# A change to a kernel

A Trainium2 kernel in raw Bass. Each change is traced through the code before it is run; then its result is given, and at the end why.

## The inputs

From the reference program:

~~~python
kernel_name = 'mk_adj_preln_d4_adj_r2_574c8e'
~~~

The reference program's inputs, by name, type and shape:

~~~text
x: float32 [4096, 128]
adj: float32 [4096, 4096]
L0_gnn_W: float32 [128, 128]
L0_gnn_a: float32 [64]
L1_gnn_W_self: float32 [128, 128]
L1_gnn_W_neigh: float32 [128, 128]
L2_gnn_W_msg: float32 [128, 128]
L2_gnn_b_msg: float32 [128]
L2_gnn_W_ih: float32 [384, 128]
L2_gnn_W_hh: float32 [384, 128]
L2_gnn_b_ih: float32 [384]
L2_gnn_b_hh: float32 [384]
L3_gnn_embed: float32 [128, 128]
L3_gnn_layer: float32 [256, 128]
L3_gnn_embed_bias: float32 [128]
L3_gnn_layer_bias: float32 [128]
~~~

## The kernel

This version passes the check below. Parts that the changes do not touch are left out, as marked.

~~~python
import concourse.bass as bass
from concourse import mybir
from contextlib import ExitStack
P = 128
N = 4096
D = 128
NT = N // P
TG = 4
NG = NT // TG
GW = TG * P
HEADS = 4
HD = D // HEADS
SPLIT = 1024.0
# ... lines 14 to 17 left out
WIDE_SPREAD = 8.0
PIECE_T = NT // 2
PIECE = PIECE_T * P
NPIECE = 2 * NT
ONE_FP8 = float(0x38)
# ... lines 23 to 28 stand in the diff
OPW = HI + LO
CHUNKS = N // GW
TURNS_START, TURNS_ROWS, TURNS_MASK, TURNS_LOGITS, TURNS_OUT, TURNS_OPERAND = 3, 11, 3, 3, 4, 7
TURNS_HEAD = 4 + TURNS_LOGITS * CHUNKS + 5 + TURNS_OUT * CHUNKS + 1
TURNS_TILE = TURNS_MASK * CHUNKS + HEADS * TURNS_HEAD
# ... lines 34 to 36 left out
UNITS = ((0, 1), (2, 3), (4, 5), (6,), (7,))
# ... lines 38 to 40 left out
M_SELF, M_NEIGH, M_MSG, M_HR, M_HZ, M_HN, M_EMB, M_TOP, M_BOT = range(9)
NM = 9
M_IH = NM
N_RAW = (NM + 3) * D
R_EMB, R_LAY = 0, D
R_COL = 2 * D
N_ROWS = R_COL + 8
W_TOP = 4096.0
def build_graph_stack(nc, x_rows, adj_pieces, proj, consts0, matrices, vectors, p1_rows, out_rows):
    fp32, fp16, u8, u32 = mybir.dt.float32, mybir.dt.float16, mybir.dt.uint8, mybir.dt.uint32
# ... lines 51 to 53 left out
    AX = mybir.AxisListType
    import math
    SCALE = 1.0 / math.sqrt(HD)
    with ExitStack() as ctx:
        def sb(name, shape, dt):
            return ctx.enter_context(nc.sbuf_tensor(name, shape, dt))
        def sem(name):
            return ctx.enter_context(nc.semaphore(name))
        adj = sb("adj", [P, NT, NT, P], u8)
        x = sb("x", [P, NT, D], fp32)
        hs_a = sb("hs_a", [P, NT, 2, D], fp16)
        region_op = sb("region_op", [P, NT * OPW], fp16)
        region_st = sb("region_st", [P, WORK], fp32)
        ident = sb("ident", [P, D], fp32)
        ident16 = sb("ident16", [P, D], fp16)
        rowbuf = sb("rowbuf", [P, TG * HI], fp32)
        hT = sb("hT", [P, GW], fp32)
        w = sb("w", [P, NT, HEADS], fp32)
        deg = sb("deg", [P, NT], fp32)
# ... lines 73 to 75 left out
        rs = sb("rs", [P, NT], fp32)
        small = sb("small", [P, 80 + D + 44], fp32)
# ... lines 78 to 93 left out
        w_ih = take_words(3 * D)
        vec = take_words(N_ROWS)
        w16 = take_words(NM * D).bitcast(fp16).rearrange("p (a m d) -> p a m d", a=2, m=NM)
        scr = take_words(240)
# ... lines 98 to 102 left out
        raw = region_st[:, raw0:raw0 + N_RAW].rearrange("p (m d) -> p m d", d=D)
        magnitude = region_st[:, raw0 + N_RAW:raw0 + N_RAW + NM * D].rearrange("p (m d) -> p m d", d=D)
# ... lines 105 to 114 left out
        junk = w[:].rearrange("p t h -> p (t h)")
        junk8 = junk.bitcast(u8)
        b3e, b3l = vec[:, R_EMB:R_EMB + D], vec[:, R_LAY:R_LAY + D]
        b_msg = vec[:, R_COL:R_COL + 1]
        b_ih, b_hh = vec[:, R_COL + 1:R_COL + 4], vec[:, R_COL + 4:R_COL + 7]
# ... lines 120 to 123 left out
        def tile(v, t):
            return v[:, t * D:(t + 1) * D]
# ... lines 126 to 133 left out
        Z_ONLY, H_ONLY, BOTH = (0, 1), (1, 2), (0, 2)
        def pair(i, part):
            return scr[:, 4 * (i + part[0]):4 * (i + part[1])]
        dve_junk = small[:, 80:208].bitcast(u8)
        STEPS_2 = 59
        y2e, y2l, brz, b_hn = scr[:, 158:159], scr[:, 159:160], scr[:, 160:162], scr[:, 162:163]
        w_scale, w_unscale = scr[:, 172:181], scr[:, 181:190]
# ... lines 141 to 153 stand in the diff
        logits = early[:, 0:N]
        outs = early[:, N:N + HD]
        hT_all = region_st[:, 0:N]
        gen = region_st[:, N:]
        gw, wa = gen[:, 0:2 * D + 2 * HEADS], gen[:, 264:272]
# ... lines 159 to 162 left out
        a16, gxn, wa_wide = hT[:, 0:GW // 2].bitcast(fp16), hT[:, GW // 2:GW // 2 + D], hT[:, GW // 2 + D:GW]
        acc = ctx.enter_context(nc.psum_tensor("acc", [P, 8, GW], fp32))
        agg = acc[:, 0:2, :]
        bank = [acc[:, i, :] for i in range(8)]
        tr16 = bank[2].bitcast(fp16).rearrange("p (a n) -> p a n", a=2)
        S = {n: sem(n) for n in (
# ... lines 169 to 175 stand in the diff
            "msg_full", "msg_ready", "gates_full", "rz_ready", "t_ready", "n_ready", "u_ready", "uT_full",
            "relu_ready", "row16hi_ready", "row16_ready", "ssh_ready", "x3_ready", "h3_tr", "h3T_ready", "emb_full", "top_full", "p1_ready", "p1_out",
            "sqa3_ready", "ssa3_ready", "na3_ready", "tha3_in", "tha3_out", "ssc3_ready", "nz3_ready", "v3_ready", "sse3_ready",
            "ne3_ready", "sse3_half", "ln3_in", "ln3_out", "th3_in", "th3_out",
# ... lines 180 to 186 stand in the diff
        def tile_of(g, t):
            return bass.ds(g * TG + t, 1)
        def group_of(g):
            return bass.ds(g * TG, TG)
        class Steps:
            def __init__(self, eng, s):
                self.eng, self.s, self.base, self.g, self.per, self.k = eng, s, 0, 0, 0, 0
            def loop(self, g, per):
                self.g, self.per, self.k = g, per, 0
            def end(self, trips):
                assert self.k == self.per, (self.k, self.per)
                self.base += trips * self.per
                self.g, self.per, self.k = 0, 0, 0
            def step(self, ins):
                ins.then_inc(self.s, 1)
                self.k += 1
                if not self.per:
                    self.base, self.k = self.base + 1, 0
            def settle(self):
                self.eng.wait_ge(self.s, self.base + self.g * self.per + self.k)
            def link(self, ins):
                self.step(ins)
# ... lines 209 to 221 stand in the diff
            general = sp.value_load(flag, min_val=0, max_val=1)
            with sp.If(general > 0):
                sp.wait_ge(S["c1_in"], 16)
                sp.wait_ge(S["c2_in"], 16)
                sp.dma_start(x[:], x_rows).then_inc(S["gen_in"], 16)
                sp.dma_start(gw, proj).then_inc(S["gen_in"], 16)
                sp.wait_ge(S["gen_in"], 32)
                sp.sem_inc(S["turn"], 1)
                sp.wait_ge(S["turn"], TURN_END)
                sp.dma_start(raw.rearrange("p m d -> p (m d)"), matrices).then_inc(S["gen_in"], 16)
                sp.dma_start(vec, vectors).then_inc(S["gen_in"], 16)
                sp.wait_ge(S["gen_in"], 64)
                sp.sem_inc(S["turn"], 1)
            sp.sem_inc(S["p1_out"], 16)
            with sp.Fori(0, NG) as g:
                sp.wait_ge(S["p1_ready"], g + 1)
                sp.dma_start(p1_rows[:, group_of(g), :], tiles(p1_sb)).then_inc(S["p1_out"], 16)
            sp.wait_ge(S["p1_out"], 16 * NG + 16)
            sp.wait_ge(S["agg_full"], 2 * NG)
            def fetch_p1(u):
                g0, n = UNITS[u][0], len(UNITS[u])
                if u >= 2:
                    sp.wait_ge(S["v3_ready"], (UNITS[u - 2][-1] + 1) * TG)
# ... lines 245 to 247 left out
            def store(t0, t1, count):
                sp.wait_ge(S["x4_ready"], count)
                sp.dma_start(out_rows[:, t0:t1, :], x[:, t0:t1, :]).then_inc(S["out_done"], 16)
# ... lines 251 to 259 left out
            sp.wait_ge(S["out_done"], 16 * (NG + 1))
        @block.vector
        def _(dve):
            v = nc.vector
            me = Steps(dve, S["dve_step"])
            def copy(dst, src):
                return v.tensor_scalar(dst, src, 1.0, None, ALU.mult)
            def anchor():
                v.memset(small[:, 50:51], 0.0)
            def statistics(g):
# ... lines 270 to 278 left out
                v.tensor_scalar(rs[:, group_of(g)].rearrange("p (t a) -> p t a", a=1), mv[:, :, 1:2], EPS_LN,
                                1.0 / SPLIT ** 2, ALU.add, ALU.mult).then_inc(S["ve_ready"], 1)
            def normalised(g, dst, steps=True):
                for t in range(TG):
                    last = v.tensor_scalar(dst(t), x[:, tile_of(g, t), :].rearrange("p a d -> p (a d)"),
                                           mean[:, tile_of(g, t)],
                                           rs[:, tile_of(g, t)], ALU.subtract, ALU.mult)
                    if steps and t < TG - 1:
                        me.step(last)
                return last
# ... lines 289 to 300 stand in the diff
                    dve.wait_ge(S["sq0_ready"], g - EARLY + 1)
                sums_b = sums.rearrange("p (t a) -> p t a", a=1).to_broadcast([P, TG, D])
                v.scalar_tensor_tensor(xn_early[:, g % EARLY, :, :], sums_b, -1.0 / D, rows, ALU.mult,
                                       ALU.add).then_inc(S["xn0_ready"], 1)
            def projected(g):
                dve.wait_ge(S["xp_full"], g + 1)
                for half in range(2):
                    b = bank[2 + g % 2 * 2 + half][:, 0:2 * (D + HEADS)].rearrange("p (t c) -> p t c", c=D + HEADS)
                    t0 = g * TG + 2 * half
                    me.step(copy(w[:, t0:t0 + 2, :], b[:, :, D:D + HEADS]))
                    last = copy(xp[:, t0:t0 + 2, :], b[:, :, 0:D])
# ... lines 312 to 320 stand in the diff
                if g == 0:
                    dve.wait_ge(S["proj_in"], 16)
                    me.step(copy(pwa[:, 0:D], pw[:, 0:D]))
                    me.step(v.tensor_tensor_reduce(out=junk, in0=pw[:, D:2 * D], in1=pw[:, D:2 * D], scale=1.0, scalar=0.0,
                                                   op0=ALU.mult, op1=ALU.add, accum_out=ext[:, 8:9]))
                    dve.wait_ge(S["wa_full"], 1)
# ... lines 327 to 348 stand in the diff
            def weighted(g):
                y = xp[:, g * TG:(g + 1) * TG, :]
                yh = y.rearrange("p t (h d) -> p (t h) d", d=HD)
                wb = w_rs[:, g * TG:(g + 1) * TG, :].rearrange("p t h -> p (t h)")
                wb = wb.rearrange("p (c a) -> p c a", a=1).to_broadcast([P, TG * HEADS, HD])
                v.tensor_tensor(yh, yh, wb, ALU.mult).then_inc(S["y_ready"], 1)
            def operand_low(g):
                dve.wait_ge(S["y_ready"], g + 1)
                dve.wait_ge(S["hi0_ready"], g + 1)
                v.tensor_tensor(op0[:, g * TG:(g + 1) * TG, HI:HI + D], xp[:, g * TG:(g + 1) * TG, :],
                                op0[:, g * TG:(g + 1) * TG, 0:D], ALU.subtract).then_inc(S["op0_ready"], 1)
            weighted(0)
            dve.wait_ge(S["whi_ready"], 1)
            v.tensor_tensor(op0[:, :, HI + D:OPW], w[:], op0[:, :, D:D + HEADS], ALU.subtract).then_inc(S["wlo_ready"], 1)
            for g in range(NG):
# ... lines 364 to 387 stand in the diff
                                        1e-12, None, ALU.max))
                me.link(v.reciprocal(rden, rden))
                num = sums[:, :, 0:D].rearrange("p t (h d) -> p t h d", d=HD)
                rb = rden.rearrange("p (t h a) -> p t h a", h=HEADS, a=1).to_broadcast([P, TG, HEADS, HD])
                v.tensor_tensor(xn.rearrange("p t (h d) -> p t h d", d=HD), num, rb, ALU.mult).then_inc(S["acc_read"], 1)
# ... lines 393 to 398 stand in the diff
            def high_operand(g, count, xnew):
                dve.wait_ge(S["rs_ready"], g + count + 1)
                normalised(g, lambda t: xnew[:, t, :]).then_inc(S["xnew_ready"], 1)
            def low_operand(g, count, xnew, hs):
                dve.wait_ge(S["hi_ready"], g + count + 1)
                dve.wait_ge(S["xnew_ready"], g + count + 1)
# ... lines 405 to 415 stand in the diff
                def row_of(v3, i):
                    return v3[:, bass.ds(i, 1), :].rearrange("p a d -> p (a d)")
                def tile_statistics(i, at, scale):
# ... lines 419 to 425 left out
                    v.tensor_scalar(grs, gmv[:, 1:2], EPS_LN, scale, ALU.add, ALU.mult).then_inc(turn, 1)
                    dve.wait_ge(turn, at + 4)
                    v.tensor_scalar(gxn, row_of(x, i), gmv[:, 0:1], grs, ALU.subtract, ALU.mult).then_inc(turn, 1)
                dve.wait_ge(turn, 2)
                copy(wa, bank[0][:, 0:2 * HEADS]).then_inc(turn, 1)
                with dve.Fori(0, NT) as i:
# ... lines 432 to 436 left out
                    copy(tile(pT, 0), bank[0][:, 0:D]).then_inc(turn, 1)
                    dve.wait_ge(turn, at + 8)
                    copy(hT_all[:, bass.ds(i * D, D)], tile(pT, 0)).then_inc(turn, 1)
                    dve.wait_ge(turn, at + 10)
                    copy(row_of(xp, i), bank[1][:, 0:D]).then_inc(turn, 1)
                with dve.Fori(0, NT) as i:
# ... lines 443 to 451 left out
                    for h in range(HEADS):
                        k = at + (CHUNKS * TURNS_MASK + h * TURNS_HEAD)
                        dve.wait_ge(turn, k)
                        copy(wa_wide, wa[:, h:h + 1].to_broadcast([P, D])).then_inc(turn, 1)
                        dve.wait_ge(turn, k + 1)
                        copy(tile(pT, 0), hT_all[:, bass.ds(i * D, D)]).then_inc(turn, 1)
                        dve.wait_ge(turn, k + 3)
                        copy(s_dst, bank[1][:, 0:1]).then_inc(turn, 1)
                        for c in range(CHUNKS):
# ... lines 461 to 463 left out
                            v.tensor_scalar(lc, bank[2], s_dst, SCALE, ALU.add, ALU.mult).then_inc(turn, 1)
# ... lines 465 to 469 left out
                        v.tensor_reduce(gmax, logits, AX.X, ALU.max).then_inc(turn, 1)
# ... lines 471 to 473 left out
                        v.reciprocal(gden, gden).then_inc(turn, 1)
                        dve.wait_ge(turn, k + 4)
                        v.memset(outs, 0.0).then_inc(turn, 1)
                        for c in range(CHUNKS):
                            kc = k + (5 + c * TURNS_OUT)
                            dve.wait_ge(turn, kc + 1)
                            copy(pT, bank[3]).then_inc(turn, 1)
# ... lines 481 to 485 left out
                with dve.Fori(0, NT) as i:
                    at = i * TURNS_OPERAND + TURN_OPERAND
                    tile_statistics(i, at, 1.0 / SPLIT ** 2)
                    hi = hs_a[:, bass.ds(i, 1), 0, :].rearrange("p a d -> p (a d)")
                    lo = hs_a[:, bass.ds(i, 1), 1, :].rearrange("p a d -> p (a d)")
                    dve.wait_ge(turn, at + 5)
                    v.tensor_scalar(hi, gxn, 0.0, None, ALU.max).then_inc(turn, 1)
# ... lines 493 to 532 stand in the diff
                v.scalar_tensor_tensor(aT16[:, 1, :], src, 1.0 / SPLIT, aT16[:, 0, :], ALU.mult,
                                       ALU.subtract).then_inc(S["aT_ready"], 1)
            with dve.Fori(0, NG) as g:
                me.loop(g, TG + 1 + 2 * TG + 1 + (TG - 1))
# ... lines 537 to 605 left out
            def layer2(a, b, c):
                A, B, E = a is not None, b is not None, c is not None
# ... lines 608 to 618 left out
                part = BOTH if B and E else H_ONLY if B else Z_ONLY
# ... lines 620 to 674 left out
            def layer3(u):
                groups = UNITS[u]
                n, g0, g1 = len(groups), groups[0], groups[-1]
                cols = TG * n
# ... lines 679 to 747 left out
                for t0 in range(0, cols, 2 if last_unit else TG):
                    t1 = t0 + (2 if last_unit else TG)
# ... lines 750 to 763 left out
        def _(pool):
            q = nc.gpsimd
            def power(dst, src, half):
                return q.tensor_tensor(dst, src, half, ALU.pow)
            def fetch(it):
# ... lines 769 to 799 stand in the diff
                for first, per in ((TURN_ROWS, TURNS_ROWS), (TURN_OPERAND, TURNS_OPERAND)):
                    with pool.Fori(0, NT) as i:
                        pool.wait_ge(S["turn"], i * per + (first + 3))
                        power(grs, grs, mhalf[:, 0:1]).then_inc(S["turn"], 1)
                pool.wait_ge(S["turn"], TURN_END + 1)
            with pool.Fori(0, NG) as g:
                inverse_deviation(g, NG)
            def norm_h(g):
                pool.wait_ge(S["ssh_ready"], g + 1)
                power(col4(NE_H), col4(SSH), phalf).then_inc(S["nrmh_ready"], 1)
            def norm_e(g, count):
                pool.wait_ge(S["sqe_ready"], g + count + 1)
                power(col4(NE_E), col4(SSE), phalf).then_inc(S["nrme_ready"], 1)
            def norm_z(g):
                pool.wait_ge(S["sqz_ready"], g + 1)
                power(col4(NE_Z), col4(SSZ), phalf).then_inc(S["nrmz_ready"], 1)
# ... lines 816 to 826 left out
            for u, groups in enumerate(UNITS):
# ... lines 828 to 830 left out
                power(c3(NA3, n), c3(SSA3, n), phalf_wide).then_inc(S["na3_ready"], 1)
                pool.wait_ge(S["ssc3_ready"], u + 1)
                power(c3(NZ3, n), c3(SSC3, n), phalf_wide).then_inc(S["nz3_ready"], 1)
                pool.wait_ge(S["sse3_ready"], u + 1)
                power(c3(NE3, n), c3(SSE3, n), phalf_wide).then_inc(S["ne3_ready"], 1)
        @block.scalar
        def _(act):
            a = nc.scalar
            def square_rows(g):
                act.wait_ge(S["xn0_ready"], g + 1)
                if g >= 2:
                    act.wait_ge(S["sq0_ready"], g - 1)
                for t in range(TG):
                    last = a.activation(tile(square_junk, g % 2 * TG + t), xn_early[:, g % EARLY, t, :], ACT.Square,
                                        accum_out=rs[:, g * TG + t:g * TG + t + 1])
# ... lines 846 to 854 left out
            act.wait_ge(S["shift_ready"], 1)
            wf = w[:].rearrange("p t h -> p (t h)")
            a.activation(wf, wf, ACT.Exp, bias=log_split, scale=SCALE).then_inc(S["w_ready"], 1)
            act.wait_ge(S["w_ready"], 1)
            a.copy(op0[:, :, D:D + HEADS], w[:]).then_inc(S["whi_ready"], 1)
            with act.Fori(0, NG) as g:
                act.wait_ge(S["y_ready"], g + 1)
                a.copy(op0[:, group_of(g), 0:D], xp[:, group_of(g), :]).then_inc(S["hi0_ready"], 1)
# ... lines 863 to 870 left out
            def high_aggregate(g, cnt, square):
# ... lines 872 to 875 left out
                a.activation(aT16[:, 0, :], src, ACT.Copy, scale=1.0 / SPLIT).then_inc(S["aThi_ready"], 1)
# ... lines 877 to 880 left out
            def logarithms(part, n):
                act.wait_ge(S["ln_in"], n)
                a.activation(pair(LNP, part), pair(CL, part), ACT.Ln, bias=1.0)
                a.activation(pair(LNM, part), pair(CL, part), ACT.Ln, bias=1.0, scale=-1.0).then_inc(S["ln_out"], 1)
# ... lines 885 to 887 left out
            act.wait_ge(S["flag_ready"], 1)
            general = act.value_load(flag, min_val=0, max_val=1)
            with act.If(general > 0):
                with act.Fori(0, NT) as i:
                    for h in range(HEADS):
                        k = CHUNKS * TURNS_MASK + h * TURNS_HEAD + 4 + CHUNKS * TURNS_LOGITS + 2
# ... lines 894 to 899 stand in the diff
                high_part(g, NG, tiles(dT), hs_b, ACT.Relu)
            def layer2(s, b, c):
                A, B, E = s is not None, b is not None, c is not None
                if A:
                    if not (isinstance(s, int) and s == 0):
# ... lines 905 to 910 left out
                if A:
                    act.wait_ge(S["msg_full"], s + 1)
                    a.activation(msgT, bank[6], ACT.Relu, bias=b_msg, scale=w_unscale[:, M_MSG:M_MSG + 1]).then_inc(S["msg_ready"], 1)
# ... lines 914 to 916 left out
                if B:
# ... lines 918 to 920 left out
                    square_sums(lambda t: tile(dT, t), col4(SSH), 1.0 / SPLIT).then_inc(S["ssh_ready"], 1)
                if A:
                    act.wait_ge(S["gates_full"], s + 1)
                    a.activation(rT, bank[4], ACT.Sigmoid, bias=brz[:, 0:1], scale=w_unsplit[:, M_HR:M_HR + 1])
                    a.activation(zT, bank[5], ACT.Sigmoid, bias=brz[:, 1:2], scale=w_unsplit[:, M_HZ:M_HZ + 1]).then_inc(S["rz_ready"], 1)
# ... lines 926 to 928 left out
                if A:
                    act.wait_ge(S["t_ready"], s + 1)
                    a.activation(rT, rT, ACT.Tanh, bias=b_ih[:, 2:3]).then_inc(S["n_ready"], 1)
                if B or E:
                    logarithms(BOTH if B and E else H_ONLY if B else Z_ONLY, b + 1 if B else NG + 1)
                if B:
                    act.wait_ge(S["emb_full"], b + 1)
                    square_sums(lambda t: tile(bank[3], t), col4(SSE), w_unsplit[:, M_EMB:M_EMB + 1]).then_inc(S["sqe_ready"], 1)
                    act.wait_ge(S["top_full"], b + 1)
                    act.wait_ge(S["p1_out"], b * 16 + 16)
                    a.activation(p1_sb, bank[4], ACT.Copy, scale=w_unsplit[:, M_TOP:M_TOP + 1]).then_inc(S["p1_ready"], 1)
# ... lines 940 to 958 left out
            def layer3(u):
                groups = UNITS[u]
# ... lines 961 to 972 left out
                for t in range(TG * n):
# ... lines 974 to 976 left out
                    last = a.activation(tile(junk8, t % TG), tile(v_rows, t), ACT.Square,
                                        accum_out=w_ih[:, 8 * SSE3 + t:8 * SSE3 + t + 1])
# ... lines 979 to 983 left out
                a.activation(c3(LNM3, n), c3(CLIP3, n), ACT.Ln, bias=1.0, scale=-1.0).then_inc(S["ln3_out"], 1)
# ... lines 985 to 989 left out
        def _(pe):
            mm = nc.tensor.matmul
            adj8 = adj[:].bitcast(fp8)
# ... lines 993 to 1005 left out
            def early_projection(g):
# ... lines 1007 to 1009 left out
                for t in range(TG):
                    half, s = t // 2, (t % 2) * (D + HEADS)
# ... lines 1012 to 1015 left out
            mm(bank[7][:, 0:HEADS], pw[:, D:2 * D], pw[:, 2 * D:2 * D + HEADS], start=True, stop=True).then_inc(S["wa_full"], 1)
            pe.wait_ge(S["c0_in"], 16)
            for g in range(NG):
                early_transposes(g)
                if g == 1:
                    pe.wait_ge(S["pwa_ready"], 1)
# ... lines 1022 to 1032 stand in the diff
                pe.wait_ge(adj_in[it], 16)
            for g in range(NG):
                pe.wait_ge(S["op0_ready"], g + 1)
                for it in range(FIRST_TILES):
                    if g == 0:
                        tile_is_in(it)
# ... lines 1039 to 1049 stand in the diff
                        last = nc.tensor.transpose(tr16[:, part, t * D:(t + 1) * D], src(part, t), ident16[:])
                return last
            def rows_times(srcT, m, dst):
                for t in range(TG):
                    for part, other in ((0, 0), (0, 1), (1, 0)):
                        last = mm(tile(dst, t), srcT[:, part, t * D:(t + 1) * D], w16[:, other, m, :],
# ... lines 1056 to 1061 left out
            def own_transposes(s):
                c = s % NG
                if s == 0:
                    pe.wait_ge(S["w16_ready"], 1)
                hs = hs_a if s < NG else hs_b
                split_transposes(lambda part, t: hs[:, c * TG + t, part, :]).then_inc(S["pre_tr"], 1)
            def own_self(s):
# ... lines 1069 to 1071 left out
                else:
                    pe.wait_ge(S["w16_ready"], 1)
                rows_times(hT16, M_SELF, bank[4]).then_inc(S["l1_self"], 1)
            def neighbours(s):
# ... lines 1076 to 1104 left out
            def new_transposes(s):
                pe.wait_ge(S["row16_ready"], s - NG + 1)
                split_transposes(lambda part, t: row16[:, part, t, :]).then_inc(S["h3_tr"], 1)
# ... lines 1108 to 1139 left out
            own = {1: {50: own_transposes, 60: own_self}, 2: {62: own_transposes}, 3: {}}
            after = {1: {8: neighbours},
                     2: {1: hidden_gates, 6: message, 11: message_gates},
                     3: {}}
# ... lines 1144 to 1150 stand in the diff
                                       18: (bottom, FOURTH + 1), 19: (bottom, FOURTH + 2)},
                          FOURTH + 4: {28: (norms, FOURTH + 3), 34: (bottom, FOURTH + 3)}}
            def aggregate(s, first, end):
                layer, c = s // NG + 1, s % NG
                hs = hs_b if layer == 2 else hs_a
                if s == THIRD and first == 0:
                    pe.wait_ge(S["t_ready"], NG)
                elif s == FOURTH and first == 0:
                    pe.wait_ge(S["x3_ready"], NG)
                elif s > FOURTH and first == 0:
                    pe.wait_ge(S["aT_ready"], s - 3)
                elif s >= 2 and first == 0:
                    pe.wait_ge(S["aT_ready"], s - 1)
                dst = (bank[BANKS_3[c % 4]] if layer == 3 else agg[:, s % 2, :]).rearrange("p (a b) -> p a b", a=TG)
                for k in range(first, end):
                    jt, part = k // 2, k % 2
                    if k in ball_steps.get(s, {}):
                        step, group = ball_steps[s][k]
# ... lines 1169 to 1197 stand in the diff
                mm(bank[0][:, 0:2 * HEADS], gw[:, D:2 * D], gw[:, 2 * D:2 * D + 2 * HEADS], start=True, stop=True).then_inc(turn, 1)
                with pe.Fori(0, NT) as i:
                    at = i * TURNS_ROWS + TURN_ROWS
                    pe.wait_ge(turn, at + 6)
                    nc.tensor.transpose(bank[0][:, 0:D], gxn, ident[:]).then_inc(turn, 1)
                    pe.wait_ge(turn, at + 9)
                    mm(bank[1][:, 0:D], tile(pT, 0), gw[:, 0:D], start=True, stop=True).then_inc(turn, 1)
                with pe.Fori(0, NT) as i:
# ... lines 1206 to 1211 left out
                    for h in range(HEADS):
# ... lines 1213 to 1216 left out
                        for c in range(CHUNKS):
                            pe.wait_ge(turn, at + (k + 4 + c * TURNS_LOGITS))
                            mm(bank[2], wa_wide, hT_all[:, c * GW:(c + 1) * GW], start=True, stop=True).then_inc(turn, 1)
                        k += 4 + CHUNKS * TURNS_LOGITS + 5
                        for c in range(CHUNKS):
                            pe.wait_ge(turn, at + (k + c * TURNS_OUT))
                            transposes(lambda t: logits[:, (c * TG + t) * P:(c * TG + t + 1) * P], bank[3]).then_inc(turn, 1)
                            pe.wait_ge(turn, at + (k + c * TURNS_OUT + 2))
                            for t in range(TG):
                                last = mm(bank[4][:, 0:HD], tile(pT, t), xp[:, c * TG + t, h * HD:(h + 1) * HD],
# ... lines 1227 to 1235 stand in the diff
            aggregate(SECOND, 0, 40)
            aggregate(THIRD, 0, 11)
            aggregate(FIRST, 36, 40)
            aggregate(THIRD, 11, 26)
            new_transposes(FIRST - 1)
# ... lines 1241 to 1289 left out
~~~

## The check

Each version is built for the chip and then run in the instruction-level simulator with its race detector on. The run must end, and the outputs must be finite and agree with the reference within bounds. A version can fail by a data race, a semaphore race, a deadlock, NaN or inf, wrong values, a read of memory that it has not written, or a refusal by the build. The simulator fills memory that was never written with NaN and refuses most reads of bytes that still belong to an earlier tile.

## Change 1, to the kernel above

~~~diff
--- before.py
+++ after.py
@@ -23,6 +23,8 @@
 WORK = 3 * PIECE
 AHEAD = 12
 EARLY = 3
+PIECES = ((0, 1), (1, 2), (2, 4), (4, 6), (6, 8))
+BATCHES = ((0, 4), (4, 7), (7, 8))
 FIRST_TILES = 4
 HI = D + HEADS + 1
 LO = D + HEADS
@@ -141,13 +143,14 @@
         w_unsplit = scr[:, 190:199]
         ih_scale = scr[:, 208:210]
         mhalf, phalf = small[:, 4:8], small[:, 8:12]
-        mhalf_wide = mhalf[:, 0:1].to_broadcast([P, NT // 2])
         top, topall = small[:, 232:241], small[:, 241:250]
+        floor = scr[:, 199:208]
         ext, extall = small[:, 211:220], small[:, 220:229]
         log_split = small[:, 28:29]
         w_rs = small[:, 80:208].rearrange("p (t h) -> p t h", h=HEADS)
         rden = small[:, 32:48]
         ones_col = small[:, 48:49]
+        ones_row = hT[0:4, 0:P]
         odd, wide = small[:, 208:209], small[:, 209:210]
         flag = small[0:1, 210:211].bitcast(mybir.dt.int32)
         st = small[:, 52:76].rearrange("p (t s) -> p t s", s=6)
@@ -169,7 +172,7 @@
             "proj_in", "c0_in", "c1_in", "c2_in",
             "consts_set", "dve_step", "act_step", "pool_step",
             "ve_ready", "rs_ready", "st_free", "wa_full", "wa_done", "xn0_ready", "tr0_full", "hT0_ready", "xp_full", "xp_read",
-            "sq0_ready", "var0_ready", "rs0_ready", "pwa_ready", "ext_ready", "extall_ready", "spread_ready", "spreadall_ready", "shift_ready", "w_ready", "whi_ready", "wlo_ready", "y_ready", "hi0_ready", "op0_ready",
+            "sq0_ready", "var0_ready", "rs0_ready", "pwa_ready", "ext_ready", "gen_step", "extT_full", "diag_ready", "extall_ready", "spread_ready", "spreadall_ready", "shift_ready", "w_ready", "whi_ready", "wlo_ready", "y_ready", "hi0_ready", "op0_ready",
             "acc_full", "acc_read", "xnew_ready", "hi_ready", "hs_ready",
             "top_ready", "topall_ready", "w16_ready", "odd_ready", "odd_sum", "flag_ready", "turn", "gen_in",
             "pre_tr", "pre_hT", "agg_full", "aThi_ready", "aT_ready", "l1_self", "l1_neigh",
@@ -180,7 +183,7 @@
             "nrmh_ready", "nrme_ready", "nrmz_ready", "sqe_ready", "sqz_ready", "ln_in", "ln_out", "th_in", "th_out", "tha_in", "tha_out",
             "z_ready", "coef_ready", "zs_ready", "bhi_ready", "norms_full", "ssa_ready", "ssc_ready", "p2_full", "v_ready",
             "x4_ready", "out_done")}
-        x_in = [sem(f"x_in{g}") for g in range(NG)]
+        x_in = [sem(f"x_in{i}") for i in range(len(PIECES))]
         p1_in3 = [sem(f"p1_in{u}") for u in range(len(UNITS))]
         adj_in = [sem(f"adj_in{it}") for it in range(NT)]
         block = ctx.enter_context(nc.Block())
@@ -209,13 +212,14 @@
                 self.settle()
         @block.sync
         def _(sp):
-            def fetch_x(g):
-                sp.dma_start(x[:, g * TG:(g + 1) * TG, :], x_rows[:, g * TG:(g + 1) * TG, :]).then_inc(x_in[g], 16)
+            def fetch_x(i):
+                t0, t1 = PIECES[i][0] * TG, PIECES[i][1] * TG
+                sp.dma_start(x[:, t0:t1, :], x_rows[:, t0:t1, :]).then_inc(x_in[i], 16)
             fetch_x(0)
+            sp.dma_start(ident[:], consts0).then_inc(S["c0_in"], 16)
             sp.dma_start(pw, proj).then_inc(S["proj_in"], 16)
-            sp.dma_start(ident[:], consts0).then_inc(S["c0_in"], 16)
-            for g in range(1, NG):
-                fetch_x(g)
+            for i in range(1, len(PIECES)):
+                fetch_x(i)
             sp.dma_start(raw.rearrange("p m d -> p (m d)"), matrices).then_inc(S["c1_in"], 16)
             sp.dma_start(vec, vectors).then_inc(S["c2_in"], 16)
             sp.wait_ge(S["flag_ready"], 1)
@@ -289,12 +293,13 @@
             v.memset(mhalf, -0.5)
             v.memset(ones_col, 1.0)
             v.memset(log_split, math.log(SPLIT))
+            v.memset(ones_row, 1.0)
             me.link(v.memset(phalf, 0.5))
             v.memset(small[:, 49:50], 0.0).then_inc(S["consts_set"], 1)
             def centred(g):
                 sums = mean[:, g * TG:(g + 1) * TG]
                 rows = x[:, g * TG:(g + 1) * TG, :]
-                dve.wait_ge(x_in[g], 16)
+                dve.wait_ge(x_in[[lo <= g < hi for lo, hi in PIECES].index(True)], 16)
                 me.link(v.tensor_reduce(sums, rows, AX.X, ALU.add))
                 if g >= EARLY:
                     dve.wait_ge(S["tr0_full"], g - EARLY + 1)
@@ -312,9 +317,9 @@
                     if half == 0:
                         me.step(last)
                 last.then_inc(S["xp_read"], 1)
-            def variances(half, groups):
-                dve.wait_ge(S["sq0_ready"], groups)
-                cols = rs[:, half * NT // 2:(half + 1) * NT // 2]
+            def variances(i):
+                dve.wait_ge(S["sq0_ready"], BATCHES[i][1])
+                cols = rs[:, BATCHES[i][0] * TG:BATCHES[i][1] * TG]
                 v.tensor_scalar(cols, cols, 1.0 / D, EPS_LN, ALU.mult, ALU.add).then_inc(S["var0_ready"], 1)
             for g in range(NG):
                 centred(g)
@@ -327,22 +332,27 @@
                     me.link(copy(pwa[:, D:D + HEADS], bank[7][:, 0:HEADS]))
                     v.memset(small[:, 50:51], 0.0).then_inc(S["pwa_ready"], 1)
                 if g == 5:
-                    variances(0, NG // 2)
+                    variances(0)
                 if g >= 2:
                     projected(g - 2)
-            variances(1, NG)
+            variances(1)
             projected(NG - 2)
+            variances(2)
             projected(NG - 1)
             dve.wait_ge(S["xp_read"], NG)
-            dve.wait_ge(S["rs0_ready"], 2)
+            dve.wait_ge(S["rs0_ready"], len(BATCHES))
             rs_b = rs[:].rearrange("p (t a) -> p t a", a=1).to_broadcast([P, NT, HEADS])
             me.link(v.tensor_tensor(w[:], w[:], rs_b, ALU.mult))
             v.tensor_reduce(ext[:, 0:4], w[:].rearrange("p t h -> p h t"), AX.X, ALU.max).then_inc(S["ext_ready"], 1)
             me.link(v.tensor_reduce(ext[:, 4:8], w[:].rearrange("p t h -> p h t"), AX.X, ALU.min))
             v.tensor_scalar(ext[:, 4:8], ext[:, 4:8], -1.0, None, ALU.mult).then_inc(S["spread_ready"], 1)
             me.step(v.memset(op0[:, :, D + HEADS:HI], 1.0))
+            dve.wait_ge(S["extT_full"], 1)
+            me.link(v.tensor_reduce(rden[0:4, 0:1], bank[7][0:4, 0:P], AX.X, ALU.max))
+            v.tensor_scalar(rden[0:4, 4:8], ident[0:4, 0:4], rden[0:4, 0:1], None, ALU.mult).then_inc(S["diag_ready"], 1)
             dve.wait_ge(S["extall_ready"], 1)
-            top_b = extall[:, 0:4].rearrange("p (a h) -> p a h", a=1).to_broadcast([P, NT, HEADS])
+            me.step(copy(extall[:, 0:4], bank[7][:, P:P + 4]))
+            top_b = bank[7][:, P:P + 4].rearrange("p (a h) -> p a h", a=1).to_broadcast([P, NT, HEADS])
             v.tensor_tensor(w[:], w[:], top_b, ALU.subtract).then_inc(S["shift_ready"], 1)
             dve.wait_ge(S["w_ready"], 1)
             me.link(v.tensor_tensor(w_rs, w[:], rs_b, ALU.mult))
@@ -364,24 +374,24 @@
                 if g + 1 < NG:
                     weighted(g + 1)
                 operand_low(g)
-            dve.wait_ge(S["spreadall_ready"], 1)
-            me.link(v.tensor_tensor(rden[:, 0:4], extall[:, 0:4], extall[:, 4:8], ALU.add))
-            me.link(v.tensor_reduce(wide, rden[:, 0:4], AX.X, ALU.max))
-            me.link(v.tensor_scalar(wide, wide, WIDE_SPREAD / SCALE, None, ALU.is_gt))
-            me.link(v.tensor_scalar(rden[:, 4:5], extall[:, 8:9], (60000.0 / SPLIT) ** 2 / D, None, ALU.is_gt))
-            me.link(v.tensor_tensor(wide, wide, rden[:, 4:5], ALU.max))
             dve.wait_ge(S["c0_in"], 16)
             me.step(copy(ident16[:], ident[:]))
+            dve.wait_ge(S["c1_in"], 16)
+            me.link(v.tensor_scalar(magnitude.bitcast(u32), raw[:, 0:NM, :].bitcast(u32), 0x7FFFFFFF, None, ALU.bitwise_and))
+            v.tensor_reduce(top, magnitude, AX.X, ALU.max).then_inc(S["top_ready"], 1)
+            def spread_is_wide():
+                dve.wait_ge(S["spreadall_ready"], 1)
+                me.link(v.tensor_tensor(rden[:, 0:4], extall[:, 0:4], extall[:, 4:8], ALU.add))
+                me.link(v.tensor_reduce(wide, rden[:, 0:4], AX.X, ALU.max))
+                me.link(v.tensor_scalar(wide, wide, WIDE_SPREAD / SCALE, None, ALU.is_gt))
+                me.link(v.tensor_scalar(rden[:, 4:5], extall[:, 8:9], (60000.0 / SPLIT) ** 2 / D, None, ALU.is_gt))
+                me.link(v.tensor_tensor(wide, wide, rden[:, 4:5], ALU.max))
             def attend(g, prev):
                 last = isinstance(g, int) and g == NG - 1
                 if prev is not None:
                     low_operand(prev, 0, xn, hs_a)
-                if last:
-                    dve.wait_ge(S["c1_in"], 16)
-                    me.link(v.tensor_scalar(magnitude.bitcast(u32), raw[:, 0:NM, :].bitcast(u32), 0x7FFFFFFF, None, ALU.bitwise_and))
-                    v.tensor_reduce(top, magnitude, AX.X, ALU.max).then_inc(S["top_ready"], 1)
                 dve.wait_ge(S["acc_full"], (g + 1) * TG)
-                sums = acc[:, bass.ds(g % 2 * TG, TG), :] if not isinstance(g, int) else acc[:, g % 2 * TG:(g % 2 + 1) * TG, :]
+                sums = acc[:, TG:2 * TG, :]
                 me.step(v.tensor_scalar(deg[:, group_of(g)].rearrange("p (t a) -> p t a", a=1), sums[:, :, D + HEADS:HI],
                                         1.0, None, ALU.mult))
                 me.link(v.tensor_scalar(rden.rearrange("p (t h) -> p t h", h=HEADS), sums[:, :, D:D + HEADS],
@@ -393,6 +403,11 @@
                 dve.wait_ge(S["acc_read"], g + 1)
                 me.link(v.tensor_tensor(x[:, group_of(g), :], x[:, group_of(g), :], xn, ALU.add))
                 statistics(g)
+                if last:
+                    dve.wait_ge(S["spreadall_ready"], 1)
+                    me.link(v.tensor_reduce(odd, deg[:], AX.X, ALU.min))
+                    me.link(v.tensor_scalar(odd, odd, 0.5, None, ALU.is_lt))
+                    v.tensor_tensor(odd, odd, wide, ALU.max).then_inc(S["odd_ready"], 1)
                 high_operand(g, 0, xn)
                 if last:
                     low_operand(g, 0, xn, hs_a)
@@ -405,11 +420,37 @@
                 v.scalar_tensor_tensor(hs[:, group_of(g), 1, :], xnew, 0.0, hs[:, group_of(g), 0, :],
                                        ALU.max, ALU.subtract).then_inc(S["hs_ready"], 1)
                 dve.wait_ge(S["hs_ready"], g + count + 1)
+            def prepare_weights(me):
+                dve.wait_ge(S["c2_in"], 16)
+                dve.wait_ge(S["topall_ready"], 1)
+                me.link(v.tensor_scalar(floor, topall, 1e-30, 1.0 / W_TOP, ALU.max, ALU.mult))
+                me.link(v.reciprocal(w_scale, floor))
+                for m in range(NM):
+                    me.step(v.tensor_scalar(raw[:, m, :], raw[:, m, :], w_scale[:, m:m + 1], None, ALU.mult))
+                me.settle()
+                me.link(copy(w16[:, 0, :, :], raw[:, 0:NM, :]))
+                me.step(v.tensor_tensor(w16[:, 1, :, :], raw[:, 0:NM, :], w16[:, 0, :, :], ALU.subtract))
+                me.step(v.tensor_scalar(w_unsplit, floor, 1.0 / SPLIT, None, ALU.mult))
+                me.step(copy(w_unscale, floor))
+                me.step(v.tensor_scalar(ih_scale, w_scale[:, M_HR:M_HZ + 1], SPLIT, None, ALU.mult))
+                me.link(v.tensor_scalar(b_hn, w_scale[:, M_HN:M_HN + 1], SPLIT, None, ALU.mult))
+                me.step(v.tensor_tensor(b_hn, b_hn, b_hh[:, 2:3], ALU.mult))
+                me.step(v.tensor_tensor(brz, b_ih[:, 0:2], b_hh[:, 0:2], ALU.add))
+                for i in range(2):
+                    me.step(v.tensor_scalar(tile(w_ih, i), raw[:, M_IH + i, :], ih_scale[:, i:i + 1], None, ALU.mult))
+                me.step(copy(tile(w_ih, 2), raw[:, M_IH + 2, :]))
+                for b, y2 in ((b3e, y2e), (b3l, y2l)):
+                    me.link(v.tensor_tensor_reduce(out=dve_junk[:, 0:D], in0=b, in1=b, scale=1.0, scalar=0.0, op0=ALU.mult,
+                                                   op1=ALU.add, accum_out=y2))
+                v.memset(small[:, 51:52], 0.0).then_inc(S["w16_ready"], 1)
             attend(0, None)
-            with dve.Fori(1, NG - 1) as g:
-                me.loop(g - 1, 4 + 2 * TG + 1 + TG - 1)
+            attend(1, 0)
+            spread_is_wide()
+            prepare_weights(me)
+            with dve.Fori(2, NG - 1) as g:
+                me.loop(g - 2, 4 + 2 * TG + 1 + TG - 1)
                 attend(g, g - 1)
-            me.end(NG - 2)
+            me.end(NG - 3)
             attend(NG - 1, NG - 2)
             def general_attention():
                 turn = S["turn"]
@@ -493,40 +534,16 @@
                     dve.wait_ge(turn, at + 6)
                     v.scalar_tensor_tensor(lo, gxn, 0.0, hi, ALU.max, ALU.subtract).then_inc(turn, 1)
                 dve.wait_ge(turn, TURN_END + 1)
-            me.link(v.tensor_reduce(odd, deg[:], AX.X, ALU.min))
-            me.link(v.tensor_scalar(odd, odd, 0.5, None, ALU.is_lt))
-            v.tensor_tensor(odd, odd, wide, ALU.max).then_inc(S["odd_ready"], 1)
+                prepare_weights(Steps(dve, S["gen_step"]))
             dve.wait_ge(S["odd_sum"], 1)
-            v.tensor_scalar(flag, bank[4][0:1, 0:1], 0.5, None, ALU.is_gt).then_inc(S["flag_ready"], 1)
+            v.tensor_scalar(flag, bank[3][0:1, 0:1], 0.5, None, ALU.is_gt).then_inc(S["flag_ready"], 1)
+            me.link(v.tensor_scalar(deg[:], deg[:], 1.0, None, ALU.max))
+            me.link(v.reciprocal(deg[:], deg[:]))
             dve.wait_ge(S["flag_ready"], 1)
             general = dve.value_load(flag, min_val=0, max_val=1)
             with dve.If(general > 0):
                 general_attention()
-            dve.wait_ge(S["c2_in"], 16)
-            me.step(v.tensor_scalar(deg[:], deg[:], 1.0, None, ALU.max))
-            dve.wait_ge(S["topall_ready"], 1)
-            me.link(v.tensor_scalar(topall, topall, 1e-30, 1.0 / W_TOP, ALU.max, ALU.mult))
-            me.link(v.reciprocal(w_scale, topall))
-            for m in range(NM):
-                me.step(v.tensor_scalar(raw[:, m, :], raw[:, m, :], w_scale[:, m:m + 1], None, ALU.mult))
-            me.settle()
-            me.link(copy(w16[:, 0, :, :], raw[:, 0:NM, :]))
-            me.step(v.tensor_tensor(w16[:, 1, :, :], raw[:, 0:NM, :], w16[:, 0, :, :], ALU.subtract))
-            me.step(v.tensor_scalar(w_unsplit, topall, 1.0 / SPLIT, None, ALU.mult))
-            me.step(copy(w_unscale, topall))
-            me.step(v.tensor_scalar(ih_scale, w_scale[:, M_HR:M_HZ + 1], SPLIT, None, ALU.mult))
-            me.step(v.tensor_scalar(b_hn, w_scale[:, M_HN:M_HN + 1], SPLIT, None, ALU.mult))
-            me.link(v.reciprocal(deg[:], deg[:]))
             me.step(v.tensor_scalar(deg[:], deg[:], w_unscale[:, M_NEIGH:M_NEIGH + 1], None, ALU.mult))
-            me.step(v.tensor_tensor(b_hn, b_hn, b_hh[:, 2:3], ALU.mult))
-            me.step(v.tensor_tensor(brz, b_ih[:, 0:2], b_hh[:, 0:2], ALU.add))
-            for i in range(2):
-                me.step(v.tensor_scalar(tile(w_ih, i), raw[:, M_IH + i, :], ih_scale[:, i:i + 1], None, ALU.mult))
-            me.step(copy(tile(w_ih, 2), raw[:, M_IH + 2, :]))
-            for b, y2 in ((b3e, y2e), (b3l, y2l)):
-                me.link(v.tensor_tensor_reduce(out=junk, in0=b, in1=b, scale=1.0, scalar=0.0, op0=ALU.mult,
-                                               op1=ALU.add, accum_out=y2))
-            v.memset(small[:, 51:52], 0.0).then_inc(S["w16_ready"], 1)
             def low_aggregate(g, count):
                 dve.wait_ge(S["aThi_ready"], g + count + 1)
                 src = agg[:, bass.ds((g + count) % 2, 1), :].rearrange("p a n -> p (a n)") if count < 2 * NG else bank[BANKS_3[g % 4]]
@@ -769,31 +786,28 @@
                 src = adj_pieces[2 * it:2 * it + 2].rearrange("a p n -> p a n")
                 dst = adj[:].bitcast(fp8)[:, it, :, :].rearrange("p (a j) n -> p a (j n)", a=2)
                 pool.dma_start(dst, src).then_inc(adj_in[it], 16)
+            pool.wait_ge(x_in[2], 16)
             for it in range(AHEAD):
                 fetch(it)
             pool.wait_ge(S["consts_set"], 1)
             def inverse_deviation(g, count):
                 pool.wait_ge(S["ve_ready"], g + count + 1)
                 power(rs[:, group_of(g)], rs[:, group_of(g)], mhalf).then_inc(S["rs_ready"], 1)
-            def first_deviations(half):
-                cols = rs[:, half * NT // 2:(half + 1) * NT // 2]
-                pool.wait_ge(S["var0_ready"], half + 1)
-                power(cols, cols, mhalf_wide).then_inc(S["rs0_ready"], 1)
-            first_deviations(0)
-            for it in range(AHEAD, AHEAD + 4):
-                fetch(it)
-            first_deviations(1)
-            pool.wait_ge(S["ext_ready"], 1)
-            q.partition_all_reduce(extall[:, 0:4], ext[:, 0:4], P, bass.bass_isa.ReduceOp.max).then_inc(S["extall_ready"], 1)
-            for it in range(AHEAD + 4, NT):
+            def first_deviations(i):
+                cols = rs[:, BATCHES[i][0] * TG:BATCHES[i][1] * TG]
+                pool.wait_ge(S["var0_ready"], i + 1)
+                half = mhalf[:, 0:1].to_broadcast([P, (BATCHES[i][1] - BATCHES[i][0]) * TG])
+                power(cols, cols, half).then_inc(S["rs0_ready"], 1)
+            for i in range(len(BATCHES)):
+                first_deviations(i)
+            for it in range(AHEAD, NT):
                 fetch(it)
             pool.wait_ge(S["spread_ready"], 1)
             q.partition_all_reduce(extall[:, 4:9], ext[:, 4:9], P, bass.bass_isa.ReduceOp.max).then_inc(S["spreadall_ready"], 1)
-            with pool.Fori(0, NG - 1) as g:
-                inverse_deviation(g, 0)
             pool.wait_ge(S["top_ready"], 1)
             q.partition_all_reduce(topall, top, P, bass.bass_isa.ReduceOp.max).then_inc(S["topall_ready"], 1)
-            inverse_deviation(NG - 1, 0)
+            with pool.Fori(0, NG) as g:
+                inverse_deviation(g, 0)
             pool.wait_ge(S["flag_ready"], 1)
             general = pool.value_load(flag, min_val=0, max_val=1)
             with pool.If(general > 0):
@@ -894,6 +908,7 @@
                         act.wait_ge(S["turn"], i * TURNS_TILE + (TURN_ATTEND + k))
                         a.activation(logits, logits, ACT.Exp, bias=gmax, accum_out=gden).then_inc(S["turn"], 1)
                 act.wait_ge(S["turn"], TURN_END + 1)
+                act.wait_ge(S["w16_ready"], 2)
             with act.Fori(0, NG) as g:
                 own_rows_T(g, 0)
                 high_aggregate(g, 0, False)
@@ -1022,11 +1037,15 @@
                 if g:
                     early_projection(g - 1)
             early_projection(NG - 1)
+            pe.wait_ge(S["ext_ready"], 1)
+            nc.tensor.transpose(bank[7][0:4, 0:P], ext[:, 0:4], ident[:]).then_inc(S["extT_full"], 1)
+            pe.wait_ge(S["diag_ready"], 1)
+            mm(bank[7][:, P:P + 4], ones_row, rden[0:4, 4:8], start=True, stop=True).then_inc(S["extall_ready"], 1)
             pe.wait_ge(S["wlo_ready"], 1)
             def attend(it, jts):
                 for jt in jts:
-                    mm(bank[it % (2 * TG)][:, 0:HI], adj8[:, it, jt, :], op0[:, jt, 0:HI], start=(jt == 0), stop=False)
-                    last = mm(bank[it % (2 * TG)][:, 0:LO], adj8[:, it, jt, :], op0[:, jt, HI:OPW], start=False,
+                    mm(bank[TG + it % TG][:, 0:HI], adj8[:, it, jt, :], op0[:, jt, 0:HI], start=(jt == 0), stop=False)
+                    last = mm(bank[TG + it % TG][:, 0:LO], adj8[:, it, jt, :], op0[:, jt, HI:OPW], start=False,
                               stop=(jt == NT - 1))
                 return last
             def tile_is_in(it):
@@ -1039,11 +1058,6 @@
                     last = attend(it, range(g * TG, (g + 1) * TG))
                     if g == NG - 1:
                         last.then_inc(S["acc_full"], 1)
-            for it in range(FIRST_TILES, NT):
-                tile_is_in(it)
-                if it % TG == 0 and it >= 2 * TG:
-                    pe.wait_ge(S["acc_read"], it // TG - 1)
-                attend(it, range(NT)).then_inc(S["acc_full"], 1)
             def split_transposes(src):
                 for part in range(2):
                     for t in range(TG):
@@ -1144,7 +1158,9 @@
             late = {15: new_transposes, 26: embed, 32: own_part}
             back = {44: update_back}
             FIRST, SECOND, THIRD, FOURTH = range(2 * NG, 2 * NG + 4)
-            both_zero = {10: own_transposes, 16: own_self, 24: neighbours}
+            AHEAD_1 = 44
+            both_zero = {45: own_transposes, 50: own_self, 57: neighbours}
+            both_one = {20: own_transposes, 30: own_self, 34: neighbours}
             ball_steps = {FOURTH: {36: (norms, FIRST), 37: (norms, SECOND), 40: (bottom, FIRST), 41: (bottom, SECOND)},
                           FOURTH + 1: {48: (norms, THIRD), 49: (norms, FOURTH), 52: (bottom, THIRD), 53: (bottom, FOURTH)},
                           FOURTH + 3: {12: (norms, FOURTH + 1), 13: (norms, FOURTH + 2),
@@ -1169,29 +1185,38 @@
                         step(group)
                     if s == 1 and k in both_zero:
                         both_zero[k](0)
-                    if k and s not in (0, 1) and s <= FIRST and k in after[(s - 1) // NG + 1]:
+                    if s == 2 and k in both_one:
+                        both_one[k](1)
+                    if k and s not in (0, 1, 2) and s <= FIRST and k in after[(s - 1) // NG + 1]:
                         after[(s - 1) // NG + 1][k](s - 1)
                     if k in late and NG <= s - 2 < 2 * NG - 1:
                         late[k](s - 2)
                     if k in back and NG <= s - 1 < 2 * NG - 1:
                         back[k](s - 1)
-                    if s and k in own[layer]:
+                    if s > 1 and k in own[layer]:
                         own[layer][k](s)
-                    if (c == 0 or s in (SECOND, THIRD, FOURTH)) and jt % TG == 0 and part == 0:
+                    if (c == 0 or s in (1, SECOND, THIRD, FOURTH)) and jt % TG == 0 and part == 0:
                         pe.wait_ge(S["hs_ready"], (layer - 1) * NG + jt // TG + 1)
                     last = mm(dst, hs[:, jt, part, :], adj8[:, c * TG:(c + 1) * TG, jt, :],
                               start=(k == 0), stop=(k == 2 * NT - 1))
                 if end == 2 * NT:
                     last.then_inc(S["agg_full"], 1)
-            pe.wait_ge(S["acc_read"], NG - 1)
-            aggregate(0, 0, 36)
-            pe.wait_ge(S["acc_read"], NG)
+            for it in range(FIRST_TILES, NT):
+                if it % TG == 0:
+                    if it >= 2 * TG:
+                        aggregate(0, 2 * it - 4 * TG, 2 * it - 2 * TG)
+                    pe.wait_ge(S["acc_read"], it // TG)
+                tile_is_in(it)
+                attend(it, range(NT)).then_inc(S["acc_full"], 1)
+            aggregate(0, 48, 56)
+            aggregate(1, 0, 24)
             pe.wait_ge(S["odd_ready"], 1)
-            mm(bank[4][0:1, 0:1], odd, ones_col, start=True, stop=True).then_inc(S["odd_sum"], 1)
-            aggregate(0, 36, 56)
+            mm(bank[3][0:1, 0:1], odd, ones_col, start=True, stop=True).then_inc(S["odd_sum"], 1)
+            aggregate(1, 24, AHEAD_1)
             pe.wait_ge(S["flag_ready"], 1)
             general = pe.value_load(flag, min_val=0, max_val=1)
             with pe.If(general > 0):
+                mm(bank[1].rearrange("p (a b) -> p a b", a=TG), hs_a[:, 0, 0, :], adj8[:, 0:TG, 0, :], start=False, stop=True)
                 mm(bank[0].rearrange("p (a b) -> p a b", a=TG), hs_a[:, 0, 0, :], adj8[:, 0:TG, 0, :], start=False, stop=True)
                 turn = S["turn"]
                 pe.wait_ge(turn, 1)
@@ -1227,9 +1252,12 @@
                                           start=(t == 0), stop=(t == TG - 1))
                             last.then_inc(turn, 1)
                 pe.wait_ge(turn, TURN_END + 1)
+                pe.wait_ge(S["w16_ready"], 2)
                 aggregate(0, 0, 56)
+                aggregate(1, 0, AHEAD_1)
             aggregate(0, 56, 2 * NT)
-            for s in range(1, 2 * NG):
+            aggregate(1, AHEAD_1, 2 * NT)
+            for s in range(2, 2 * NG):
                 aggregate(s, 0, 2 * NT)
             aggregate(FIRST, 0, 36)
             update_back(FIRST - 1)
~~~

### Trace

1. Diff in order.
 - `PIECES` and `BATCHES` are new.
 - `floor` is `scr[:, 199:208]`. `ones_row` is `hT[0:4, 0:P]`. `mhalf_wide` goes.
 - Three semaphores are added: `gen_step`, `extT_full`, `diag_ready`. `x_in` goes from 8 to 5.
 - x loads become five DMAs, and `ident` loads before `pw`.
 - `variances` uses three batches.
 - The cross-partition maximum moves from Pool to a PE transpose plus matmul in bank 7.
 - `top` is computed before attention. `spread_is_wide` and `prepare_weights` follow `attend(1, 0)`. `odd` moves into the last attend, and the flag cell moves from bank 4 to bank 3.
 - Attention sums use banks 4 to 7 only. `aggregate(0)` is interleaved in bank 0, and part of `aggregate(1)` runs before the flag in bank 1.
 - Pool order changes. The general branch prepares the weights again.

2. Names, space and counts. `w_unsplit` ends at 199 and `ih_scale` starts at 208, so the nine words of `floor` are disjoint from both. Semaphores: +3 -3 = 0. `centred(g)` maps g=0 to piece 0, g=3 to piece 2 (2,4) and g=7 to piece 4. Each piece DMA increments its own semaphore by 16, as the waits ask. Pool's new wait on `x_in[2]` is met by an unconditional SP load.

3. Batches. At g=5, `variances(0)` waits `sq0_ready` 4 and takes columns 0:16. `variances(1)` waits 7 and takes 16:28. `variances(2)` waits 8 and takes 28:32. ACT may still write column 28 onward during batch 1, which is disjoint. Pool raises `rs0_ready` three times and DVE waits 3. Fetches of adj tiles 12 to 31 now follow `var0_ready` 3 instead of partly `ext_ready`. The printed destination is `adj` only; the definitions of the early scratch are left out. The sizes of `region_op` (4240 words) and `region_st` (6144 words) leave room for that scratch outside `adj`.

4. New maximum. DVE raises `ext_ready` on the reduce into `ext[:, 0:4]`; PE waits for it and transposes to `bank[7][0:4, 0:P]`. `ident` was waited on by PE through `c0_in`, and DVE reads `ident[0:4, 0:4]` only after `extT_full`, so that order is transitive. DVE's max goes to `rden[0:4, 0:1]`, is settled by `me.link`, and the diagonal goes to columns 4:8. PE waits `diag_ready`, then K=4, M=128, N=4 gives head h's maximum in column h on every partition. The matmul touches bank 7 only after DVE's read of it. `top_b` is one PSUM input beside SBUF `w`, which the Trainium skill's PSUM page allows.

5. Does `ones_row` still hold ones at that matmul? It is memset before `consts_set`, and `diag_ready` comes later on DVE. The printed aliases of `hT` (`a16`, `gxn`, `wa_wide`) belong to later phases or the general branch. The destination of the early transposes is in left-out lines, so no overwrite can be shown. This remains the weakest spot.

6. Does attention overwrite bank 7 while `top_b` is read? PE waits `wlo_ready`, which lies behind `whi_ready`, `w_ready` and `shift_ready`. Banks 4 and 5 of the projection were read by DVE before that too. Closed.

7. Bank reuse. it=0..3 write banks 4..7. At it=4 PE waits `acc_read` 1, at it=8 it waits 2, at it=28 it waits 7. `acc_read` rises on the last instruction that needs the sums, after the deg and rden reads on strict-FIFO DVE. `sums = acc[:, TG:2 * TG, :]` matches every group.

8. Deadlock over `hs_ready`? At it=8, `aggregate(0, 0, 8)` needs `hs_ready` 1. DVE gives it in `attend(1, 0)`, whose `low_operand(0)` precedes its wait for `acc_full` 8. At it=12, steps 8..16 need 2, from the start of `attend(2, 1)`, after the weights. At it=28, steps 40..48 need 6, from `attend(6, 5)`. Steps 48..56 need 7, from `attend(7, 6)`. No wait turns back on PE. `inverse_deviation(0)` now follows `topall` on Pool, but `top_ready` is raised before `attend(0)`, and `c1_in` is unconditional.

9. Step counts. The loop now has g=2..6, five trips; `me.loop(g - 2, ...)` and `me.end(NG - 3)` = 5 agree. The attend body inside the loop adds no step, since `last` is false there. The removed links in the last attend lie outside the loop.

10. Weights early. `topall` is kept and `floor` carries the clamped value. `w_scale`, `w_unscale` and `w_unsplit` follow from it with links between dependent steps. `dve_junk` aliases `w_rs`, whose last use is `weighted(7)`, earlier. The placement of `w16` and `w_ih` is left out; `vec` from the same carving is loaded early, so at least that part is free in attention.

11. Odd and flag. `odd` reads all of `deg` after the rden links settled the last write. `wide` is settled earlier. PE waits `odd_ready` between steps 24 of `aggregate(1)`; it writes bank 3, which nothing else holds then. deg clamp and reciprocal are linked. The final deg scaling is a `step` without a settle. A DVE reader that waits for PE output depends on `aT_ready`, raised later on the same FIFO, so completion is covered there; the reader lines are left out.

12. Layer order. s=1 runs group 0 at 45, 50, 57, all at or past `AHEAD_1` = 44, so no weight is read before the flag. s=2 runs group 1 at 20, 30, 34, then `own[1]` at 50 and 60 for group 2; s=3 runs `neighbours(2)` at 8. Each group is handled once. `neighbours(1)` needs ACT and DVE to finish group 0, whose PE inputs were issued in s=1. `own_self(0)` writes bank 4 after `hs_ready` 8 was waited at `aggregate(0)` step 56, so the sums are read. Closed.

13. General branch. The extra matmul closes bank 1's open group, and both aggregates restart with `start` at k=0. SP refetches `raw` and `vec` before turn `TURN_END + 1`, DVE prepares again on `gen_step`, and PE and ACT wait `w16_ready` 2. Both increments come from DVE in order.

14. Forecast: the traced order, counts and banks close. The riskiest new access is the matmul on `ones_row`, ordered after its memset by `diag_ready`; the remaining risk is an unprinted early use of `hT`. A pass is the likelier result, with a race or wrong values from hidden aliasing behind it.

Verdict before the run: it passes the check (chance of passing: 77 in 100).

### Result

The version passed the check.

## Why change 1 passed

A near version deadlocked:

~~~text
DeadlockException: Deadlock detected!
simulate(): machine quiescent with 26 timeline(s) still parked — deadlock:
  core 0 I-2801: parked on SemWait { wait: SyncWait { sync_type: semaphore, id: 141, ant_name: Some("top_ready"), wait_mode: sem_ge_imm, wait_value: Some(1), wait_reg: None }, receive_overhead_ns: 35 }
  core 0 I-318: parked on SemWait { wait: SyncWait { sync_type: semaphore, id: 109, ant_name: Some("rs_ready"), wait_mode: sem_ge_imm, wait_value: Some(1), wait_reg: None }, receive_overhead_ns: 7 }
[cut]
~~~

From that version to this one:

~~~diff
--- before.py
+++ after.py
@@ -375,5 +375,10 @@
                     weighted(g + 1)
                 operand_low(g)
-            def ident_and_spread():
+            dve.wait_ge(S["c0_in"], 16)
+            me.step(copy(ident16[:], ident[:]))
+            dve.wait_ge(S["c1_in"], 16)
+            me.link(v.tensor_scalar(magnitude.bitcast(u32), raw[:, 0:NM, :].bitcast(u32), 0x7FFFFFFF, None, ALU.bitwise_and))
+            v.tensor_reduce(top, magnitude, AX.X, ALU.max).then_inc(S["top_ready"], 1)
+            def spread_is_wide():
                 dve.wait_ge(S["spreadall_ready"], 1)
                 me.link(v.tensor_tensor(rden[:, 0:4], extall[:, 0:4], extall[:, 4:8], ALU.add))
@@ -382,9 +387,4 @@
                 me.link(v.tensor_scalar(rden[:, 4:5], extall[:, 8:9], (60000.0 / SPLIT) ** 2 / D, None, ALU.is_gt))
                 me.link(v.tensor_tensor(wide, wide, rden[:, 4:5], ALU.max))
-                dve.wait_ge(S["c0_in"], 16)
-                me.step(copy(ident16[:], ident[:]))
-                dve.wait_ge(S["c1_in"], 16)
-                me.link(v.tensor_scalar(magnitude.bitcast(u32), raw[:, 0:NM, :].bitcast(u32), 0x7FFFFFFF, None, ALU.bitwise_and))
-                v.tensor_reduce(top, magnitude, AX.X, ALU.max).then_inc(S["top_ready"], 1)
             def attend(g, prev):
                 last = isinstance(g, int) and g == NG - 1
@@ -446,5 +446,5 @@
             attend(0, None)
             attend(1, 0)
-            ident_and_spread()
+            spread_is_wide()
             prepare_weights(me)
             with dve.Fori(2, NG - 1) as g:
~~~

The easiest place to break was Pool's new order. Pool now runs `pool.wait_ge(S["top_ready"], 1)` and the `topall` reduction before `with pool.Fori(0, NG) as g: inverse_deviation(g, 0)`. `attend(0, None)` on DVE calls `high_operand`, which waits for `rs_ready` 1, and only that Pool loop can raise it to 1; the other `rs_ready` increments shown come later on Pool.

This version raises `top_ready` by `v.tensor_reduce(top, magnitude, AX.X, ALU.max).then_inc(S["top_ready"], 1)` before `attend(0, None)`. The DMA wait directly in front of that work, `c1_in`, is met by an unconditional SP load. Pool can therefore pass on to `rs_ready`.

In the near version the same reduce sat in `ident_and_spread()`, called after `attend(1, 0)`. DVE waited in `attend(0, None)` for `rs_ready` 1, while Pool waited for `top_ready` 1, which DVE would raise only later. The message lists both waits: I-2801 on `top_ready` (likely Pool) and I-318 on `rs_ready` (likely DVE).

The rule comes from the code: each engine's stream meets its waits in program order, so a signal placed behind a wait cannot release that wait. `spread_is_wide()` may stay late, because Pool's `spread_ready` is raised before attention and DVE alone consumes `spreadall_ready` there.

On a chip. No chip run of this version is shown, and a pass in the simulator leaves that open.

The trace in hindsight. The forecast was right. Step 8 decided it: "`top_ready` is raised before `attend(0)`, and `c1_in` is unconditional" is exactly the line that separates this version from the near one, though the step gives it one sentence and never spells out the cycle.

The recounts agree: `region_op` 4240 words, `region_st` 6144, five loop trips, `aggregate(0)` steps 0 to 8 at it=8 and 40 to 48 at it=28, and `hs_ready` 7 for 48 to 56.

Steps 3, 5, 10 and 11 rested partly on left-out lines. The pass settles for the checker the doubt over an early overwrite of `ones_row` in `hT`, on the path that ran. Whether the general branch of step 13 ran is not shown. Step 14 ranked `ones_row` above the Pool order, the place that broke nearby.

To carry over. When a wait is moved ahead of a loop on one engine, find the increment that meets it and check that the producing engine reaches that increment before its own first wait on the loop's output.
